# A change to a kernel

A Trainium2 kernel in Tile. Each change is traced through the code before it is run; then its result is given, and at the end why.

## The inputs

From the reference program:

~~~python
kernel_name = 'mk_conv_seq_d2_conv_nchw96_679cf8'
~~~

The reference program's inputs, by name, type and shape:

~~~text
x: float32 [32, 96, 56, 56]
L0_conv_conv_w: float32 [96, 1, 7, 7]
L0_conv_conv_b: float32 [96]
L0_conv_ln_g: float32 [96]
L0_conv_ln_b: float32 [96]
L0_conv_w1: float32 [96, 384]
L0_conv_b1: float32 [384]
L0_conv_w2: float32 [384, 96]
L0_conv_b2: float32 [96]
L0_conv_layer_scale: float32 [96, 1, 1]
L1_conv_conv_w: float32 [96, 1, 5, 5]
L1_conv_conv_b: float32 [96]
L1_conv_x_proj_w: float32 [14, 96]
L1_conv_dt_w: float32 [96, 6]
L1_conv_dt_b: float32 [96]
L1_conv_A_logs: float32 [96, 4]
L1_conv_Ds: float32 [96]
~~~

## The kernel

This version passes the check below.

~~~python
from contextlib import ExitStack
import concourse.bass as bass
import concourse.tile as tile
from concourse import mybir
from concourse._compat import with_exitstack
from concourse.masks import make_identity
F32 = mybir.dt.float32
AF = mybir.ActivationFunctionType
ALU = mybir.AluOpType
PSUM = bass.MemoryType.PSUM
DRAM = bass.MemoryType.DRAM
B, C, H, W = 32, 96, 56, 56
B2, BI = 2, 16
ROWS = B2 * H
COLS = BI * W
HALF = COLS // 2
L = H * W
F = 4 * C
N, R = 4, 6
K1, K2 = 7, 5
WP = 2 * H - 1
CH = 784
NCH = L // CH
BK = CH // 2
LN_EPS = 1e-5
EPS = 1e-9
DG = C // 3
NG = 3
@with_exitstack
def convnext_then_scan_kernel(
    ctx: ExitStack,
    tc: tile.TileContext,
    x: bass.AP,
    c1w: bass.AP,
    c1b: bass.AP,
    ln_g: bass.AP,
    ln_b: bass.AP,
    w1: bass.AP,
    b1: bass.AP,
    w2: bass.AP,
    b2: bass.AP,
    ls: bass.AP,
    c2w: bass.AP,
    c2b: bass.AP,
    xp: bass.AP,
    xpT: bass.AP,
    dtwT: bass.AP,
    dtb: bass.AP,
    alog: bass.AP,
    ds: bass.AP,
    out: bass.AP,
):
    nc = tc.nc
    const = ctx.enter_context(tc.tile_pool(name="const", bufs=1))
    dram = ctx.enter_context(tc.tile_pool(name="dram", bufs=1, space=DRAM))
    conv1_d = dram.tile([C, ROWS, COLS], F32, name="conv1_d")
    block_d = dram.tile([C, ROWS, COLS], F32, name="block_d")
    conv2_d = dram.tile([C, ROWS, COLS], F32, name="conv2_d")
    rstd_d = dram.tile([ROWS, COLS], F32, name="rstd_d")
    taps1_d = dram.tile([C, WP * K1], F32, name="taps1_d")
    taps2_d = dram.tile([C, WP * K2], F32, name="taps2_d")
    def column(src, n, name):
        t = const.tile([n, 1], F32, name=name)
        nc.sync.dma_start(t, src.rearrange("(p o) -> p o", o=1))
        return t
    def across(src, parts, n, name):
        t = const.tile([parts, n], F32, name=name)
        nc.sync.dma_start(t, src.rearrange("(o n) -> o n", o=1).to_broadcast([parts, n]))
        return t
    ident = const.tile([128, 128], F32, name="ident")
    make_identity(nc, ident)
    eps_t = const.tile([128, 1], F32, name="eps_t")
    nc.gpsimd.memset(eps_t, LN_EPS)
    lift_t = const.tile([128, 2], F32, name="lift_t")
    nc.gpsimd.memset(lift_t[:, 0:1], -EPS)
    nc.gpsimd.memset(lift_t[:, 1:2], EPS)
    c1b_t = across(c1b, ROWS, C, "c1b_t")
    c2b_t = across(c2b, ROWS, C, "c2b_t")
    g_t = column(ln_g, C, "g_t")
    lnb_t = column(ln_b, C, "lnb_t")
    b2_t = column(b2, C, "b2_t")
    ls_t = column(ls, C, "ls_t")
    ls_b = across(ls, 128, C, "ls_b")
    dtb_t = column(dtb, C, "dtb_t")
    ds_t = column(ds, C, "ds_t")
    w1_t = const.tile([C, F], F32, name="w1_t")
    nc.sync.dma_start(w1_t, w1)
    b1_t = const.tile([128, 3], F32, name="b1_t")
    nc.sync.dma_start(b1_t, b1.rearrange("(f p) -> p f", p=128))
    w2_t = const.tile([128, 3, C], F32, name="w2_t")
    nc.sync.dma_start(w2_t, w2.rearrange("(f p) c -> p f c", p=128))
    xp_t = const.tile([R, C], F32, name="xp_t")
    nc.sync.dma_start(xp_t, xp[:R, :])
    xpT_t = const.tile([C, R + 2 * N], F32, name="xpT_t")
    nc.sync.dma_start(xpT_t, xpT)
    dtwT_t = const.tile([R, C], F32, name="dtwT_t")
    nc.sync.dma_start(dtwT_t, dtwT)
    a_t = const.tile([128, NG], F32, name="a_t")
    for n in range(N):
        nc.sync.dma_start(
            a_t[n * DG : (n + 1) * DG, :],
            alog[n * C : (n + 1) * C].rearrange("(g p) -> p g", p=DG),
        )
    w1c_t = const.tile([C, F], F32, name="w1c_t")
    b1p_t = const.tile([128, 3], F32, name="b1p_t")
    b2p_t = const.tile([C, 1], F32, name="b2p_t")
    wd_t = const.tile([C, C], F32, name="wd_t")
    bcw_t = const.tile([C, 32], F32, name="bcw_t")
    pick_t = const.tile([128, 128], F32, name="pick_t")
    sel_t = const.tile([128, DG], F32, name="sel_t")
    dsm_t = const.tile([C, C], F32, name="dsm_t")
    with tc.tile_pool(name="prep", bufs=1) as prep, tc.tile_pool(
        name="prep_ps", bufs=1, space=PSUM
    ) as prep_ps:
        for taps_d, cw, k, flip in ((taps1_d, c1w, K1, False), (taps2_d, c2w, K2, True)):
            kt = prep.tile([C, k * k], F32, name=f"kt{k}")
            nc.sync.dma_start(kt, cw)
            pad = prep.tile([C, WP * k], F32, name=f"pad{k}")
            nc.vector.memset(pad, 0.0)
            at = (H - 1 - k // 2) * k
            if flip:
                for i in range(k):
                    j = k - 1 - i
                    nc.vector.tensor_copy(
                        pad[:, at + i * k : at + (i + 1) * k], kt[:, j * k : (j + 1) * k]
                    )
            else:
                nc.vector.tensor_copy(pad[:, at : at + k * k], kt)
            nc.sync.dma_start(taps_d, pad)
        cen = prep.tile([C, C], F32, name="cen")
        nc.vector.tensor_scalar(cen, ident[:C, :C], -1.0 / C, None, ALU.add)
        w1g = prep.tile([C, F], F32, name="w1g")
        nc.vector.tensor_scalar(w1g, w1_t, g_t, None, ALU.mult)
        ps = prep_ps.tile([C, 512], F32, name="ps_w1")
        nc.tensor.matmul(ps[:, :F], lhsT=cen, rhs=w1g, start=True, stop=True)
        nc.vector.tensor_copy(w1c_t, ps[:, :F])
        ps = prep_ps.tile([128, 512], F32, name="ps_b1")
        for f in range(3):
            nc.tensor.matmul(
                ps[:, f : f + 1], lhsT=w1_t[:, f * 128 : (f + 1) * 128], rhs=lnb_t,
                start=True, stop=True,
            )
        nc.vector.tensor_add(b1p_t, ps[:, :3], b1_t)
        for f in range(3):
            nc.vector.tensor_mul(w2_t[:, f, :], w2_t[:, f, :], ls_b)
        nc.vector.tensor_mul(b2p_t, b2_t, ls_t)
        ps = prep_ps.tile([C, 512], F32, name="ps_wd")
        nc.tensor.matmul(ps[:, :C], lhsT=xp_t, rhs=dtwT_t, start=True, stop=True)
        nc.vector.tensor_copy(wd_t, ps[:, :C])
        nc.vector.memset(bcw_t, 0.0)
        nc.vector.tensor_copy(bcw_t[:, : 2 * N], xpT_t[:, R:])
        nc.vector.memset(pick_t, 0.0)
        for k in range(4):
            rows = slice(32 * k, 32 * k + 2 * N)
            for n in range(N):
                at = 32 * k + (k // 2) * N + n
                nc.vector.tensor_copy(
                    pick_t[rows, n * DG : (n + 1) * DG],
                    ident[rows, at : at + 1].to_broadcast([2 * N, DG]),
                )
        for n in range(N):
            rows = slice(n * DG, (n + 1) * DG)
            nc.vector.tensor_copy(sel_t[rows], ident[rows, rows])
        nc.vector.tensor_scalar(dsm_t, ident[:C, :C], ds_t, None, ALU.mult)
        nc.scalar.activation(a_t, a_t, AF.Exp)
        nc.vector.tensor_scalar(a_t, a_t, -1.0, None, ALU.mult)
    def convolve(src, taps_d, k, pool, psum, wts, c, load):
        wt = wts[c % len(wts)]
        for j in range(B2):
            rows = slice(j * H, (j + 1) * H)
            taps = bass.AP(taps_d.tensor, taps_d.offset + c * WP * k, [[k, H], [1, H * k]])
            load.dma_start(
                wt[rows, j * H * k : (j + 1) * H * k],
                taps,
            )
        xt = pool.tile([ROWS, COLS], F32, name=f"xt{k}_{c}", tag="xt")
        nc.sync.dma_start(xt, src[c])
        xv = xt.rearrange("p (b w) -> p b w", w=W)
        wv = wt.rearrange("p (m k) -> p m k", k=k)
        ps = psum.tile([ROWS, 2, 512], F32, name=f"ps{k}_{c}", tag="ps")
        mid = k // 2
        order = [mid] + [i for i in range(k) if i != mid]
        for i, kw in enumerate(order):
            dx = kw - mid
            lo, hi = max(0, -dx), W - max(0, dx)
            for s in range(2):
                pv = ps[:, s, :HALF].rearrange("p (b w) -> p b w", w=W)
                nc.tensor.matmul(
                    pv[:, :, lo:hi],
                    lhsT=wv[:, :, kw],
                    rhs=xv[:, s * (BI // 2) : (s + 1) * (BI // 2), lo + dx : hi + dx],
                    start=(i == 0),
                    stop=(i == k - 1),
                )
        return ps
    def two(t):
        return t.rearrange("p (s q) -> p s q", s=2)
    with tc.tile_pool(name="c1", bufs=3) as pool, tc.tile_pool(
        name="c1k", bufs=1
    ) as keep, tc.tile_pool(name="c1_ps", bufs=4, space=PSUM) as psum:
        wts = [keep.tile([ROWS, ROWS * K1], F32, name=f"wt1_{i}") for i in range(3)]
        for t in wts:
            nc.vector.memset(t, 0.0)
        first = keep.tile([ROWS, COLS], F32, name="first")
        acc1 = keep.tile([ROWS, COLS], F32, name="acc1")
        acc2 = keep.tile([ROWS, COLS], F32, name="acc2")
        nc.vector.memset(acc1, 0.0)
        nc.vector.memset(acc2, 0.0)
        for c in range(C):
            ps = convolve(x, taps1_d, K1, pool, psum, wts, c, nc.sync)
            ht = first if c == 0 else pool.tile([ROWS, COLS], F32, name=f"ht_{c}", tag="ht")
            nc.scalar.activation(
                two(ht), ps[:, :, :HALF], AF.Identity, bias=c1b_t[:, c : c + 1], scale=1.0
            )
            nc.gpsimd.dma_start(conv1_d[c], ht)
            if c:
                dt = pool.tile([ROWS, COLS], F32, name=f"dt_{c}", tag="dt")
                nc.vector.tensor_sub(dt, ht, first)
                nc.vector.tensor_add(acc1, acc1, dt)
                nc.scalar.activation(dt, dt, AF.Square)
                nc.vector.tensor_add(acc2, acc2, dt)
        sq = keep.tile([ROWS, COLS], F32, name="sq")
        nc.vector.tensor_mul(sq, acc1, acc1)
        nc.vector.scalar_tensor_tensor(
            acc2, in0=sq, scalar=-1.0 / C, in1=acc2, op0=ALU.mult, op1=ALU.add
        )
        nc.vector.tensor_scalar(acc2, acc2, 1.0 / C, 0.0, ALU.mult, ALU.max)
        nc.scalar.activation(acc2, acc2, AF.Sqrt, bias=eps_t[:ROWS], scale=1.0)
        nc.vector.reciprocal(acc1, acc2)
        nc.sync.dma_start(rstd_d, acc1)
    with tc.tile_pool(name="mlp", bufs=3) as pool, tc.tile_pool(
        name="mlp_h", bufs=3, space=PSUM
    ) as ps_h, tc.tile_pool(name="mlp_o", bufs=1, space=PSUM) as ps_o:
        for row in range(ROWS):
            j, m = divmod(row, H)
            xrow = j * H + H - 1 - m
            ht = pool.tile([C, COLS], F32, name=f"h_{row}", tag="h")
            nc.sync.dma_start(ht, conv1_d[:, row, :])
            rt = pool.tile([C, COLS], F32, name=f"r_{row}", tag="r")
            nc.sync.dma_start(rt, rstd_d[row : row + 1, :].to_broadcast([C, COLS]))
            xt = pool.tile([C, COLS], F32, name=f"x_{row}", tag="x")
            nc.sync.dma_start(xt, x[:, xrow, :])
            nc.vector.tensor_mul(ht, ht, rt)
            gs = []
            for f in range(3):
                ph = ps_h.tile([128, 2, 512], F32, name=f"ph_{row}_{f}", tag="ph")
                for s in range(2):
                    nc.tensor.matmul(
                        ph[:, s, :HALF],
                        lhsT=w1c_t[:, f * 128 : (f + 1) * 128],
                        rhs=ht[:, s * HALF : (s + 1) * HALF],
                        start=True,
                        stop=True,
                    )
                gt = pool.tile([128, COLS], F32, name=f"g_{row}_{f}", tag="g", bufs=6)
                nc.scalar.activation(
                    two(gt), ph[:, :, :HALF], AF.Gelu, bias=b1p_t[:, f : f + 1], scale=1.0
                )
                gs.append(gt)
            po = ps_o.tile([C, 2, 512], F32, name=f"po_{row}", tag="po")
            for f in range(3):
                for s in range(2):
                    nc.tensor.matmul(
                        po[:, s, :HALF],
                        lhsT=w2_t[:, f, :],
                        rhs=gs[f][:, s * HALF : (s + 1) * HALF],
                        start=(f == 0),
                        stop=(f == 2),
                    )
            ot = pool.tile([C, COLS], F32, name=f"o_{row}", tag="o")
            nc.vector.scalar_tensor_tensor(
                two(ot), in0=po[:, :, :HALF], scalar=b2p_t, in1=two(xt), op0=ALU.add, op1=ALU.add
            )
            nc.gpsimd.dma_start(block_d[:, row, :], ot)
    with tc.tile_pool(name="c2", bufs=3) as pool, tc.tile_pool(
        name="c2k", bufs=1
    ) as keep, tc.tile_pool(name="c2_ps", bufs=4, space=PSUM) as psum:
        wts = [keep.tile([ROWS, ROWS * K2], F32, name=f"wt2_{i}") for i in range(3)]
        for t in wts:
            nc.vector.memset(t, 0.0)
        for c in range(C):
            ps = convolve(block_d, taps2_d, K2, pool, psum, wts, c, nc.sync)
            st = pool.tile([ROWS, COLS], F32, name=f"st_{c}", tag="st")
            nc.scalar.activation(
                two(st), ps[:, :, :HALF], AF.Silu, bias=c2b_t[:, c : c + 1], scale=1.0
            )
            nc.gpsimd.dma_start(conv2_d[c], st)
    with tc.tile_pool(name="sc", bufs=2) as pool, tc.tile_pool(
        name="sc_k", bufs=1, space=PSUM
    ) as ps_k, tc.tile_pool(name="sc_ps", bufs=2, space=PSUM) as ps_bc, tc.tile_pool(
        name="sc_y", bufs=1, space=PSUM
    ) as ps_y:
        pv = ps_k.tile([128, 1024], F32, name="pv")
        nc.vector.memset(pv, 0.0)
        zero = pv[:, 1023:1024].to_broadcast([128, CH])
        run = pv[:, :CH]
        xts: dict = {}
        dus: dict = {}
        bcs: dict = {}
        bns: dict = {}
        reps: dict = {}
        ready: dict = {}
        pys: dict = {}
        carry: dict = {}
        def load(b):
            if b >= B:
                return
            j, i = divmod(b, BI)
            xt = pool.tile([C, L], F32, name=f"xs_{b}", tag="xs", bufs=3)
            nc.sync.dma_start(
                xt.rearrange("p (h w) -> p h w", w=W),
                conv2_d[:, j * H : (j + 1) * H, i * W : (i + 1) * W],
            )
            xts[b] = xt
        def product(ps, wt, xt, start=True, stop=True):
            for s in range(2):
                nc.tensor.matmul(
                    ps[:, s, :BK], lhsT=wt, rhs=xt[:, s * BK : (s + 1) * BK],
                    start=start, stop=stop,
                )
        def deltas(b):
            if b >= B:
                return
            xt = xts[b]
            for q in range(NCH):
                xq = xt[:, q * CH : (q + 1) * CH]
                pz = ps_bc.tile([128, 2, 512], F32, name=f"pz_{b}_{q}", tag="bc")
                product(pz[:C], wd_t, xq)
                du = pool.tile([C, 2, CH], F32, name=f"du_{b}_{q}", tag="du", bufs=6)
                o, z = two(du[:, 0, :]), pz[:C, :, :BK]
                nc.scalar.activation(o, z, AF.Softplus, bias=dtb_t, scale=1.0)
                nc.gpsimd.tensor_mul(du[:, 1, :], du[:, 0, :], xq)
                dus[b, q] = du
            for q in range(NCH):
                pn = ps_bc.tile([128, 2, 512], F32, name=f"pn_{b}_{q}", tag="bc")
                for k in range(4):
                    at = q * CH + (k % 2) * BK
                    nc.tensor.matmul(
                        pn[32 * k : 32 * k + 32, 0, :BK], lhsT=bcw_t, rhs=xt[:, at : at + BK],
                        start=True, stop=True, tile_position=(0, 32 * k),
                    )
                bn = pool.tile([128, BK], F32, name=f"bn_{b}_{q}", tag="bn", bufs=6)
                nc.scalar.copy(bn, pn[:, 0, :BK])
                bns[b, q] = bn
        def spread(b, q):
            du, bn = dus.pop((b, q)), bns.pop((b, q))
            pk = [
                ps_bc.tile([128, 2, 512], F32, name=f"pk_{b}_{q}_{k}", tag="bc") for k in range(2)
            ]
            for k in range(4):
                rows = slice(32 * k, 32 * k + 2 * N)
                nc.tensor.matmul(
                    pk[k // 2][:, k % 2, :BK], lhsT=pick_t[rows], rhs=bn[rows],
                    start=True, stop=True, tile_position=(32 * k, 0),
                )
            bc = pool.tile([128, 2, CH], F32, name=f"bc_{b}_{q}", tag="bc")
            for k in range(2):
                nc.scalar.copy(two(bc[:, k, :]), pk[k][:, :, :BK])
            bcs[b, q] = bc
            for g in range(NG):
                rep = pool.tile([128, 2, CH], F32, name=f"rep_{b}_{q}_{g}", tag=f"rep{g}")
                for n in range(N):
                    nc.sync.dma_start(
                        rep[n * DG : (n + 1) * DG], du[g * DG : (g + 1) * DG]
                    )
                reps[b, q, g] = rep
        def decays(b, q, g):
            if q == NCH:
                b, q = b + 1, 0
            if b >= B:
                return
            if g == 0:
                spread(b, q)
            rep = reps.pop((b, q, g))
            da = pool.tile([128, CH], F32, name=f"da_{b}_{q}_{g}", tag="da", bufs=5)
            nc.scalar.activation(da, rep[:, 0, :], AF.Exp, scale=a_t[:, g : g + 1])
            nc.scalar.activation(da, da, AF.Relu, bias=lift_t[:, 0:1], scale=1.0)
            nc.scalar.activation(da, da, AF.Identity, bias=lift_t[:, 1:2], scale=1.0)
            ut = pool.tile([128, CH], F32, name=f"u_{b}_{q}_{g}", tag="u", bufs=4)
            nc.gpsimd.tensor_mul(ut, rep[:, 1, :], bcs[b, q][:, 0, :])
            ready[b, q, g] = da, ut
        def scan(b, q, g):
            if g == 0:
                py = ps_y.tile([C, 2, 512], F32, name=f"py_{b}_{q}", tag="py")
                product(py, dsm_t, xts[b][:, q * CH : (q + 1) * CH], stop=False)
                pys[b, q] = py
            py = pys[b, q]
            da, ut = ready.pop((b, q, g))
            nc.vector.tensor_tensor_scan(
                run, da, zero, carry["p", g] if q else 1.0 / EPS, ALU.mult, ALU.add
            )
            if q < NCH - 1:
                cp = pool.tile([128, 1], F32, name=f"cp_{b}_{q}_{g}", tag=f"cp{g}")
                nc.vector.tensor_copy(cp, run[:, CH - 1 : CH])
                carry["p", g] = cp
            nc.vector.scalar_tensor_tensor(
                run, in0=run, scalar=1.0, in1=ut, op0=ALU.min, op1=ALU.mult
            )
            ht = pool.tile([128, CH], F32, name=f"hs_{b}_{q}_{g}", tag="hs", bufs=5)
            nc.vector.tensor_tensor_scan(
                ht, da, run, carry["h", g] if q else 0.0, ALU.mult, ALU.add
            )
            carry["h", g] = ht[:, CH - 1 : CH]
            hc = pool.tile([128, CH], F32, name=f"hc_{b}_{q}_{g}", tag="hc", bufs=3)
            nc.gpsimd.tensor_mul(hc, ht, bcs[b, q][:, 1, :])
            for s in range(2):
                nc.tensor.matmul(
                    py[g * DG : (g + 1) * DG, s, :BK], lhsT=sel_t,
                    rhs=hc[:, s * BK : (s + 1) * BK], start=False, stop=True,
                    tile_position=(0, g * DG),
                )
            if g == NG - 1:
                yt = pool.tile([C, CH], F32, name=f"y_{b}_{q}", tag="y")
                nc.scalar.copy(two(yt), py[:, :, :BK])
                nc.sync.dma_start(out[b, :, q * CH : (q + 1) * CH], yt)
        load(0)
        load(1)
        deltas(0)
        for g in range(NG):
            decays(0, 0, g)
        for b in range(B):
            load(b + 2)
            for q in range(NCH):
                if q == 2:
                    deltas(b + 1)
                for g in range(NG):
                    decays(b, q + 1, g)
                    scan(b, q, g)
def kernel(**inputs):
    import numpy as np
    import concourse.bacc as bacc
    from concourse.bass_utils import run_bass_kernel_spmd
    v = {k: np.asarray(a) for k, a in inputs.items()}
    laid = {
        "x": v["x"].reshape(B2, BI, C, H, W).transpose(2, 0, 3, 1, 4).reshape(C, ROWS, COLS),
        "c1w": v["L0_conv_conv_w"].reshape(C, K1 * K1),
        "c1b": v["L0_conv_conv_b"],
        "ln_g": v["L0_conv_ln_g"],
        "ln_b": v["L0_conv_ln_b"],
        "w1": v["L0_conv_w1"],
        "b1": v["L0_conv_b1"],
        "w2": v["L0_conv_w2"],
        "b2": v["L0_conv_b2"],
        "ls": v["L0_conv_layer_scale"].reshape(C),
        "c2w": v["L1_conv_conv_w"].reshape(C, K2 * K2),
        "c2b": v["L1_conv_conv_b"],
        "xp": v["L1_conv_x_proj_w"],
        "xpT": v["L1_conv_x_proj_w"].T,
        "dtwT": v["L1_conv_dt_w"].T,
        "dtb": v["L1_conv_dt_b"],
        "alog": v["L1_conv_A_logs"].T.reshape(N * C),
        "ds": v["L1_conv_Ds"],
    }
    nc = bacc.Bacc("TRN2", target_bir_lowering=False, num_devices=1)
    arrays, args = {}, []
    for name, a in laid.items():
        a = np.ascontiguousarray(a)
        arrays[f"in_{name}_dram"] = a
        args.append(
            nc.dram_tensor(
                f"in_{name}_dram", a.shape, mybir.dt.from_np(a.dtype), kind="ExternalInput"
            ).ap()
        )
    args.append(nc.dram_tensor("out_0_dram", (B, C, L), F32, kind="ExternalOutput").ap())
    with tile.TileContext(nc) as tc:
        convnext_then_scan_kernel(tc, *args)
    r = run_bass_kernel_spmd(nc, [arrays], core_ids=[0])
    return r.results[0]["out_0_dram"].reshape(B, C, H, W)
~~~

## The check

Each version is built for the chip and then run in the instruction-level simulator with its race detector on. The run must end, and the outputs must be finite and agree with the reference within bounds. A version can fail by a data race, a semaphore race, a deadlock, NaN or inf, wrong values, a read of memory that it has not written, or a refusal by the build. The simulator fills memory that was never written with NaN and refuses most reads of bytes that still belong to an earlier tile. Tile gives a tile its slot at its first write; tiles of one tag take their slots in the order in which the code first writes them, while other ready work may be reordered; a deadlock over slots is found when the kernel is built.

## Change 1, to the kernel above

~~~diff
--- before.py
+++ after.py
@@ -290,142 +290,172 @@
     ) as ps_k, tc.tile_pool(name="sc_ps", bufs=2, space=PSUM) as ps_bc, tc.tile_pool(
         name="sc_y", bufs=1, space=PSUM
     ) as ps_y:
+        pin = tc.keep_in_program_order
         pv = ps_k.tile([128, 1024], F32, name="pv")
         nc.vector.memset(pv, 0.0)
         zero = pv[:, 1023:1024].to_broadcast([128, CH])
         run = pv[:, :CH]
+        steps = B * NCH
+        units = steps * NG
         xts: dict = {}
         dus: dict = {}
-        bcs: dict = {}
         bns: dict = {}
+        bts: dict = {}
+        cts: dict = {}
         reps: dict = {}
         ready: dict = {}
+        done: dict = {}
         pys: dict = {}
         carry: dict = {}
         def load(b):
-            if b >= B:
-                return
             j, i = divmod(b, BI)
             xt = pool.tile([C, L], F32, name=f"xs_{b}", tag="xs", bufs=3)
-            nc.sync.dma_start(
+            pin(nc.sync.dma_start(
                 xt.rearrange("p (h w) -> p h w", w=W),
                 conv2_d[:, j * H : (j + 1) * H, i * W : (i + 1) * W],
-            )
+            ))
             xts[b] = xt
+        def tokens(k):
+            b, q = divmod(k, NCH)
+            return xts[b][:, q * CH : (q + 1) * CH]
         def product(ps, wt, xt, start=True, stop=True):
             for s in range(2):
-                nc.tensor.matmul(
+                pin(nc.tensor.matmul(
                     ps[:, s, :BK], lhsT=wt, rhs=xt[:, s * BK : (s + 1) * BK],
                     start=start, stop=stop,
-                )
-        def deltas(b):
-            if b >= B:
-                return
-            xt = xts[b]
-            for q in range(NCH):
-                xq = xt[:, q * CH : (q + 1) * CH]
-                pz = ps_bc.tile([128, 2, 512], F32, name=f"pz_{b}_{q}", tag="bc")
-                product(pz[:C], wd_t, xq)
-                du = pool.tile([C, 2, CH], F32, name=f"du_{b}_{q}", tag="du", bufs=6)
-                o, z = two(du[:, 0, :]), pz[:C, :, :BK]
-                nc.scalar.activation(o, z, AF.Softplus, bias=dtb_t, scale=1.0)
-                nc.gpsimd.tensor_mul(du[:, 1, :], du[:, 0, :], xq)
-                dus[b, q] = du
-            for q in range(NCH):
-                pn = ps_bc.tile([128, 2, 512], F32, name=f"pn_{b}_{q}", tag="bc")
-                for k in range(4):
-                    at = q * CH + (k % 2) * BK
-                    nc.tensor.matmul(
-                        pn[32 * k : 32 * k + 32, 0, :BK], lhsT=bcw_t, rhs=xt[:, at : at + BK],
-                        start=True, stop=True, tile_position=(0, 32 * k),
-                    )
-                bn = pool.tile([128, BK], F32, name=f"bn_{b}_{q}", tag="bn", bufs=6)
-                nc.scalar.copy(bn, pn[:, 0, :BK])
-                bns[b, q] = bn
-        def spread(b, q):
-            du, bn = dus.pop((b, q)), bns.pop((b, q))
-            pk = [
-                ps_bc.tile([128, 2, 512], F32, name=f"pk_{b}_{q}_{k}", tag="bc") for k in range(2)
-            ]
-            for k in range(4):
-                rows = slice(32 * k, 32 * k + 2 * N)
-                nc.tensor.matmul(
-                    pk[k // 2][:, k % 2, :BK], lhsT=pick_t[rows], rhs=bn[rows],
-                    start=True, stop=True, tile_position=(32 * k, 0),
-                )
-            bc = pool.tile([128, 2, CH], F32, name=f"bc_{b}_{q}", tag="bc")
-            for k in range(2):
-                nc.scalar.copy(two(bc[:, k, :]), pk[k][:, :, :BK])
-            bcs[b, q] = bc
-            for g in range(NG):
-                rep = pool.tile([128, 2, CH], F32, name=f"rep_{b}_{q}_{g}", tag=f"rep{g}")
-                for n in range(N):
-                    nc.sync.dma_start(
-                        rep[n * DG : (n + 1) * DG], du[g * DG : (g + 1) * DG]
-                    )
-                reps[b, q, g] = rep
-        def decays(b, q, g):
-            if q == NCH:
-                b, q = b + 1, 0
-            if b >= B:
-                return
+                ))
+        def delta(k):
+            pz = ps_bc.tile([128, 2, 512], F32, name=f"pz_{k}", tag="bc")
+            product(pz[:C], wd_t, tokens(k))
+            du = pool.tile([C, 2, CH], F32, name=f"du_{k}", tag="du", bufs=5)
+            o, z = two(du[:, 0, :]), pz[:C, :, :BK]
+            pin(nc.scalar.activation(o, z, AF.Softplus, bias=dtb_t, scale=1.0))
+            dus[k] = du
+        def rows_bc(k):
+            pn = ps_bc.tile([128, 2, 512], F32, name=f"pn_{k}", tag="bc")
+            for i in range(4):
+                at = (i % 2) * BK
+                pin(nc.tensor.matmul(
+                    pn[32 * i : 32 * i + 32, 0, :BK], lhsT=bcw_t, rhs=tokens(k)[:, at : at + BK],
+                    start=True, stop=True, tile_position=(0, 32 * i),
+                ))
+            bn = pool.tile([128, BK], F32, name=f"bn_{k}", tag="bn", bufs=5)
+            pin(nc.scalar.copy(bn, pn[:, 0, :BK]))
+            bns[k] = bn
+        def delta_x(k):
+            pin(nc.gpsimd.tensor_mul(dus[k][:, 1, :], dus[k][:, 0, :], tokens(k)))
+        def spread_bc(k):
+            bn = bns.pop(k)
+            pk = [ps_bc.tile([128, 2, 512], F32, name=f"pk_{k}_{i}", tag="bc") for i in range(2)]
+            for i in range(4):
+                rows = slice(32 * i, 32 * i + 2 * N)
+                pin(nc.tensor.matmul(
+                    pk[i // 2][:, i % 2, :BK], lhsT=pick_t[rows], rhs=bn[rows],
+                    start=True, stop=True, tile_position=(32 * i, 0),
+                ))
+            bt = pool.tile([128, CH], F32, name=f"bt_{k}", tag="bt", bufs=2)
+            ct = pool.tile([128, CH], F32, name=f"ct_{k}", tag="ct", bufs=3)
+            pin(nc.scalar.copy(two(bt), pk[0][:, :, :BK]))
+            pin(nc.scalar.copy(two(ct), pk[1][:, :, :BK]))
+            bts[k], cts[k] = bt, ct
+        def spread_du(i):
+            k, g = divmod(i, NG)
+            rep = pool.tile([128, 2, CH], F32, name=f"rep_{i}", tag="rep", bufs=4)
+            for n in range(N):
+                pin(nc.sync.dma_start(
+                    rep[n * DG : (n + 1) * DG], dus[k][g * DG : (g + 1) * DG]
+                ))
+            reps[i] = rep
+        def decay(i):
+            k, g = divmod(i, NG)
+            da = pool.tile([128, CH], F32, name=f"da_{i}", tag="da", bufs=5)
+            pin(nc.scalar.activation(da, reps[i][:, 0, :], AF.Exp, scale=a_t[:, g : g + 1]))
+            pin(nc.scalar.activation(da, da, AF.Relu, bias=lift_t[:, 0:1], scale=1.0))
+            pin(nc.scalar.activation(da, da, AF.Identity, bias=lift_t[:, 1:2], scale=1.0))
+            ready[i] = da
+        def drive(i):
+            ut = pool.tile([128, CH], F32, name=f"u_{i}", tag="u", bufs=5)
+            pin(nc.gpsimd.tensor_mul(ut, reps.pop(i)[:, 1, :], bts[i // NG]))
+            ready[i] = ready[i], ut
+        def scan(i):
+            k, g = divmod(i, NG)
+            q = k % NCH
+            da, ut = ready.pop(i)
+            pin(nc.vector.tensor_tensor_scan(
+                run, da, zero, carry["p", g] if q else 1.0 / EPS, ALU.mult, ALU.add
+            ))
+            if q < NCH - 1:
+                cp = pool.tile([128, 1], F32, name=f"cp_{i}", tag=f"cp{g}")
+                pin(nc.vector.tensor_copy(cp, run[:, CH - 1 : CH]))
+                carry["p", g] = cp
+            pin(nc.vector.scalar_tensor_tensor(
+                run, in0=run, scalar=1.0, in1=ut, op0=ALU.min, op1=ALU.mult
+            ))
+            ht = pool.tile([128, CH], F32, name=f"hs_{i}", tag="hs", bufs=5)
+            pin(nc.vector.tensor_tensor_scan(
+                ht, da, run, carry["h", g] if q else 0.0, ALU.mult, ALU.add
+            ))
+            carry["h", g] = ht[:, CH - 1 : CH]
+            done[i] = ht
+        def weigh(i):
+            hc = pool.tile([128, CH], F32, name=f"hc_{i}", tag="hc", bufs=3)
+            pin(nc.gpsimd.tensor_mul(hc, done.pop(i), cts[i // NG]))
+            done[i] = hc
+        def gather(i):
+            k, g = divmod(i, NG)
             if g == 0:
-                spread(b, q)
-            rep = reps.pop((b, q, g))
-            da = pool.tile([128, CH], F32, name=f"da_{b}_{q}_{g}", tag="da", bufs=5)
-            nc.scalar.activation(da, rep[:, 0, :], AF.Exp, scale=a_t[:, g : g + 1])
-            nc.scalar.activation(da, da, AF.Relu, bias=lift_t[:, 0:1], scale=1.0)
-            nc.scalar.activation(da, da, AF.Identity, bias=lift_t[:, 1:2], scale=1.0)
-            ut = pool.tile([128, CH], F32, name=f"u_{b}_{q}_{g}", tag="u", bufs=4)
-            nc.gpsimd.tensor_mul(ut, rep[:, 1, :], bcs[b, q][:, 0, :])
-            ready[b, q, g] = da, ut
-        def scan(b, q, g):
-            if g == 0:
-                py = ps_y.tile([C, 2, 512], F32, name=f"py_{b}_{q}", tag="py")
-                product(py, dsm_t, xts[b][:, q * CH : (q + 1) * CH], stop=False)
-                pys[b, q] = py
-            py = pys[b, q]
-            da, ut = ready.pop((b, q, g))
-            nc.vector.tensor_tensor_scan(
-                run, da, zero, carry["p", g] if q else 1.0 / EPS, ALU.mult, ALU.add
-            )
-            if q < NCH - 1:
-                cp = pool.tile([128, 1], F32, name=f"cp_{b}_{q}_{g}", tag=f"cp{g}")
-                nc.vector.tensor_copy(cp, run[:, CH - 1 : CH])
-                carry["p", g] = cp
-            nc.vector.scalar_tensor_tensor(
-                run, in0=run, scalar=1.0, in1=ut, op0=ALU.min, op1=ALU.mult
-            )
-            ht = pool.tile([128, CH], F32, name=f"hs_{b}_{q}_{g}", tag="hs", bufs=5)
-            nc.vector.tensor_tensor_scan(
-                ht, da, run, carry["h", g] if q else 0.0, ALU.mult, ALU.add
-            )
-            carry["h", g] = ht[:, CH - 1 : CH]
-            hc = pool.tile([128, CH], F32, name=f"hc_{b}_{q}_{g}", tag="hc", bufs=3)
-            nc.gpsimd.tensor_mul(hc, ht, bcs[b, q][:, 1, :])
+                pys[k] = ps_y.tile([C, 2, 512], F32, name=f"py_{k}", tag="py")
+                product(pys[k], dsm_t, tokens(k), stop=False)
+            hc = done.pop(i)
             for s in range(2):
-                nc.tensor.matmul(
-                    py[g * DG : (g + 1) * DG, s, :BK], lhsT=sel_t,
+                pin(nc.tensor.matmul(
+                    pys[k][g * DG : (g + 1) * DG, s, :BK], lhsT=sel_t,
                     rhs=hc[:, s * BK : (s + 1) * BK], start=False, stop=True,
                     tile_position=(0, g * DG),
-                )
-            if g == NG - 1:
-                yt = pool.tile([C, CH], F32, name=f"y_{b}_{q}", tag="y")
-                nc.scalar.copy(two(yt), py[:, :, :BK])
-                nc.sync.dma_start(out[b, :, q * CH : (q + 1) * CH], yt)
-        load(0)
-        load(1)
-        deltas(0)
-        for g in range(NG):
-            decays(0, 0, g)
-        for b in range(B):
-            load(b + 2)
-            for q in range(NCH):
-                if q == 2:
-                    deltas(b + 1)
-                for g in range(NG):
-                    decays(b, q + 1, g)
-                    scan(b, q, g)
+                ))
+        def store(k):
+            b, q = divmod(k, NCH)
+            yt = pool.tile([C, CH], F32, name=f"y_{k}", tag="y")
+            pin(nc.scalar.copy(two(yt), pys.pop(k)[:, :, :BK]))
+            pin(nc.sync.dma_start(out[b, :, q * CH : (q + 1) * CH], yt))
+        PER = NCH * NG
+        for i in range(-9, units + 3):
+            b, at = divmod(i + 9, PER)
+            if b < B:
+                if at == 0:
+                    if b == 0:
+                        load(0)
+                        load(1)
+                    for q in range(2):
+                        delta(b * NCH + q)
+                if at == 1:
+                    for q in range(2, NCH):
+                        delta(b * NCH + q)
+                    for q in range(2):
+                        rows_bc(b * NCH + q)
+                if at == 2:
+                    for q in range(2, NCH):
+                        rows_bc(b * NCH + q)
+                if at == 8 and b + 2 < B:
+                    load(b + 2)
+            if 0 <= i - 1 < units:
+                weigh(i - 1)
+            if b < B and 1 <= at <= NCH:
+                delta_x(b * NCH + at - 1)
+            if 0 <= i + 6 < units:
+                spread_du(i + 6)
+            if 0 <= i + 3 < units:
+                decay(i + 3)
+            if (i + 4) % NG == 0 and 0 <= (i + 4) // NG < steps:
+                spread_bc((i + 4) // NG)
+            if 0 <= i + 3 < units:
+                drive(i + 3)
+            if i >= 2 and (i - 2) % NG == NG - 1:
+                store((i - 2) // NG)
+            if 0 <= i < units:
+                scan(i)
+            if 0 <= i - 1 < units:
+                gather(i - 1)
 def kernel(**inputs):
     import numpy as np
     import concourse.bacc as bacc
~~~

### Trace

**Step 1, the hunks in order.**
- `pin = tc.keep_in_program_order` wraps each instruction of the scan section. `pv` and its memset stay unwrapped.
- `load` loses its bounds test. `xs` keeps 3 slots.
- `deltas` becomes `delta`, `rows_bc` and `delta_x`. `du` goes from 6 slots to 5 and `bn` from 6 to 5. PSUM tag `bc` keeps 2 slots of two banks.
- `spread` becomes `spread_bc` (`bt` with 2 slots, `ct` with 3) and `spread_du` (one tag `rep` with 4 slots, where there were three tags of 2).
- `decays` becomes `decay` and `drive`. `u` goes from 4 to 5 and `da` keeps 5.
- `scan` becomes `scan`, `weigh`, `gather` and `store`. `hs` 5, `hc` 3, `py` 1 and `y` 2 are unchanged.
- The driver becomes one loop over `i` from -9 to units+2, with units = 32*4*3 = 384 and PER = 12.

**Step 2, pinning and slots.** With issue fixed in program order, a first write that stands in the code before the last read of its slot's old tenant would wait for ever if that read needs work queued behind the write. Each tag therefore needs a count. Batch b's block covers i = 12b-9 .. 12b+2, since `divmod(i + 9, PER)`.

**Step 3, xs.** `load(b + 2)` runs at at=8, so i=12b-1, and takes the slot of xs_{b-1}. The last reader of xs_{b-1} is `product(pys[k], dsm_t, tokens(k))` for k=4b-1, in `gather(12b-3)`, at i=12b-2. That is one iteration earlier. For b=0, load(2) takes the free third slot at i=-1. `delta(8)` reads it at i=15. The guard `b + 2 < B` replaces the removed test. The margin is one iteration, and it holds.

**Step 4, du.** delta(4b), delta(4b+1) run at i=12b-9 and the other two at 12b-8. The last reader of du_k is `spread_du(3k+2)` at i=3k-4. The tightest case is du_{4b+3}, which needs du_{4b-2}, last read at 12b-10, before 12b-8. du_{4b+2} needs du_{4b-3}, last read at 12b-13. Are both halves written before the DMAs? `delta_x(4b+q)` runs at i=12b-8+q, while `spread_du(12b+3q)` runs at i=12b+3q-6. For q=0 that is -8 against -6, and for q=3 it is -5 against +3. Every half is written first.

**Step 5, bn and the PSUM tag bc.** rows_bc(4b), (4b+1) run at 12b-8 and (4b+2), (4b+3) at 12b-7. `spread_bc(k)` runs at i=3k-4. bn_{4b+3} needs bn_{4b-2}, read at 12b-10. The first use, spread_bc(4b) at 12b-4, follows the write. In PSUM, each pz or pn is evacuated by a pinned ScalarE instruction directly after its matmuls. In `spread_bc` both pk tiles are live, and 2 slots hold them. Their matmuls write pk0 (i=0,1) then pk1 (i=2,3), and the two copies follow. Nothing else of tag bc is first written between. Banks are 2*2 for bc, 2 for pv and 2 for py, which makes 8.

**Step 6, bt and ct.** bt_k is written at 3k-4 and needs bt_{k-2}, whose last reader `drive(3k-4)` runs at i=3k-7. In iteration 3k-4, drive(3k-1) still reads bt_{k-1}, the other slot. drive(3k) at i=3k-3 follows the write. ct_k needs ct_{k-3}, whose last reader `weigh(3k-7)` is at i=3k-6. ct_0 is written at i=-4 and read by weigh(0) at i=1. At i=-7, (i+4)//3 = -1 is excluded.

**Step 7, rep, da, u.** spread_du(u) runs at i=u-6 and needs rep_{u-4}. Its last reader is `drive(u-4)` at i=u-7, one iteration before. Within an iteration `decay` reads `reps[i]`, and then `drive` pops it. da_u and u_u are written at i=u-3 and need tile u-5, last read by scan(u-5) at i=u-5. First trip: i=-6 gives spread_du(0), i=-3 gives decay(0) and drive(0), and i=0 gives scan(0). `ready[i]` holds `da`, then the pair, which scan unpacks.

**Step 8, hs, cp, hc.** hs_u is written at i=u. hs_{u-5} is read by weigh at i=u-4 and, as a carry, by scan(u-2) at i=u-2. Both are earlier. cp_u (2 slots for each g) needs cp_{u-6}, read at scan(u-3). At q=0 the constants 1/EPS and 0.0 replace the carries, so a batch change does not use a stale one. hc_u is written at i=u+1 and needs hc_{u-3}, read by gather at i=u-2. `done[i]` holds ht until weigh(i) pops it and stores hc, then gather(i) pops hc in the same iteration. scan(i) between them touches only the next key.

**Step 9, py.** It has one slot. gather(3k) first writes py_k at i=3k+1. store(k-1) satisfies (i-2)//3 = k-1 with remainder 2 at that same i, and stands before gather in the body. The last gather of py_{k-1}, unit 3k-1, ran at i=3k. The read therefore precedes the overwrite. For the last trips, gather(383) is at i=384, store(127) at i=385, and i=386 stores nothing. All 128 chunks are written.

**Step 10, is anything waited on in a circle across queues?** On SP, the order in an iteration is load, the rep DMAs, then the output DMA. On ScalarE it is Softplus, the bn copies, decay, the bt/ct copies, then the y copy. On PE the store's inputs are issued in the previous iteration. Each wait points to earlier code, so no cycle arises. The printed lines do not show how `keep_in_program_order` works. It is called with the instruction each builder returns, and nothing printed suggests it drops dependencies.

**Step 11, operands and values.** GpSimd touches only SBUF (`dus`, `xts`, `reps`, `bts`, `ready`, `cts`, `done`), in keeping with the PSUM page of the Trainium skill, which bars it from PSUM. The `pn` matmuls write four 32-row column tiles, all in row tile 0. The `pk` matmuls use four row tiles: 0 and 1 write pk0 in banks s=0 and s=1, and 2 and 3 write pk1's two banks. Each row tile therefore has its own bank, which meets that page's rule on row tiles. `product(..., stop=False)` opens py with start=True over 96 partitions, and the selector matmuls add with start=False. Arithmetic and offsets match the old ones: `tokens(k)` is q*CH of batch b, and at=(i%2)*BK within it.

**Step 12, space.** du, bn and rep shrink by 6272, 1568 and 12544 bytes. bt plus ct is 15680 against 12544, and u grows by 3136. The net change is a decrease.

**Step 13, weighing.** No slot, index or operand fails. The tightest places are py_k's reuse, closed by `store` standing before `gather`, and rep's four slots, closed by drive(u-4) one iteration ahead of spread_du(u). The remaining doubt is the unseen pin call. The forecast is a pass.

Verdict before the run: it passes the check (chance of passing: 88 in 100).

### Result

The version passed the check. It also gave the right result on a Trainium2 chip.

## Why change 1 passed

A near version deadlocked:

~~~text
DeadlockException: Deadlock detected!
Tile xs_3_8455 (needed by I-8456, InstDMACopy from kernel.py::313) is waiting for a slot of tag 'xs' of pool 'sc' (bufs=3); all of that tag's slots are held by xs_0_8160, xs_1_8162, xs_2_8213.
If the tiles on a line above must be live at the same time, raise bufs= for their tag or give some of them another tag.
  line 495, in kernel: with tile.TileContext(nc) as tc:
~~~

From that version to this one:

~~~diff
--- before.py
+++ after.py
@@ -437,6 +437,6 @@
                     for q in range(2, NCH):
                         rows_bc(b * NCH + q)
-                    if b + 2 < B:
-                        load(b + 2)
+                if at == 8 and b + 2 < B:
+                    load(b + 2)
             if 0 <= i - 1 < units:
                 weigh(i - 1)
~~~

The change emits every instruction of the scan section but the memset of `pv` through `pin`, and tag `xs` has only three slots. A load that stands before the last read of the tile it replaces can therefore wait for ever: it does if that read needs work queued behind the load. The last reader of a batch's `xs` is `product(pys[k], dsm_t, tokens(k), stop=False)` for its fourth chunk. For batch 0 that is k=3, unit 9, in `gather(9)` at i=10.

The passing version loads under `if at == 8 and b + 2 < B`. `load(3)` belongs to b=1 and runs at i=11, one iteration after that read. In general the load is at 12b-1 and the read at 12b-2.

The near version kept the load inside the `at == 2` branch, so `load(3)` stood at i=5. Slots were held by `xs_0`, `xs_1` and `xs_2`, as the message says, and `xs_3` waited for one. The message does not name the blocked reader. It is likely one of the `gather` products on `xs_0`, at i=7 or 10, which stand later in pinned order. `load(2)` at i=-7 was harmless because the third slot was free.

The message shows the wait and the code shows the order, which together give the deciding rule: a pinned first write cannot wait for a slot whose release is emitted after it and needs work queued behind that write. The build raised the deadlock, so that near version gave no program.

The trace in hindsight. Step 3 decided it: it put the load at 12b-1 against the last read at 12b-2, and named `gather` as the last reader. That is exactly the margin the near version lost. One detail of step 8 is false: cp_u takes the slot of cp_{u-6} only at q=2. No `cp` is written at q=3, so at q=0 and q=1 it takes the slot of cp_{u-9}, last read by scan(u-6), which is earlier still and harmless. Recounting the rest of steps 4 to 9 and 12 gives the same numbers. Step 13 listed `py` reuse and `rep` as the tightest places and left out `xs`, whose margin in step 3 was also one iteration. Step 10 rested on the unprinted body of `keep_in_program_order`; this pass, and the near version's message, agree with pinned issue that keeps dependencies. The chip run gave the right result as well.

To carry over. When a change pins instructions to program order, find for each tag the last read of the tile being replaced, late uses in other stages included, and check that it stands in the code before the new tile's first write.
